# A change to a kernel

A Trainium2 kernel in raw Bass. Each change is traced through the code before it is run; then its result is given, and at the end why.

## The inputs

From the reference program:

~~~python
kernel_name = 'mk_flamingo_gated_d2_seqx_r8_72f58e'
~~~

The reference program's inputs, by name, type and shape:

~~~text
x: float32 [8, 128, 512]
ctx_4096: float32 [8, 128, 512]
mask_SxS2_bk0: bool [128, 128]
g_xattn: float32 [2]
g_ffn: float32 [2]
L0_ffn_lora_A: float32 [8, 16, 512]
L0_ffn_lora_B: float32 [8, 512, 16]
L0_ffn_W: float32 [512, 512]
L0_ffn_bias: float32 [512]
L0_ffn_lora_weights: float32 [8]
L1_xattn_w_q: float32 [512, 512]
L1_xattn_w_k: float32 [128, 512]
L1_xattn_w_v: float32 [128, 512]
L1_xattn_w_out: float32 [512, 512]
L1_ffn_A: float32 [64, 16, 512]
L1_ffn_B: float32 [64, 512, 16]
L1_ffn_Wr: float32 [64, 512]
~~~

## The kernel

This version passes the check below. Parts that the changes do not touch are left out, as marked.

~~~python
from contextlib import ExitStack
import numpy as np
import concourse.bass as bass
from concourse import mybir
F32 = mybir.dt.float32
BF16 = mybir.dt.bfloat16
F32R = mybir.dt.float32r
ALU = mybir.AluOpType
ACT = mybir.ActivationFunctionType
AX = mybir.AxisListType.X
B, S, D = 8, 128, 512
P = 128
C = D // P
PAIRS = B // 2
EPS = 1e-5
DELAYS = 9
TAKEN = -2.0 ** 127
HALF = S // 2
STAND_IN = -1.5 * 2.0 ** 127
FILL = 7
HEADS, GROUPS, DH = 32, 8, 16
HPG = HEADS // GROUPS
PAIRS_G = GROUPS // 2
VW = DH + 1
SLOTS = (0, 1, 0), (0, 0, 1)
TOP_ROW = 3 * 32
STACK = TOP_ROW + 4
EXPERTS, TOPK, RANK = 64, 16, 16
KR = EXPERTS * RANK
KC = KR // P
# ... lines 31 to 56 left out
MATS = list(transform_matrices())
def flamingo_kernel(nc, x, ctx_in, mask, mask_t, gates, w_base, lora_a, lora_b, lora_w, bias, wq, wk, wv, wo,
                    moe_a, moe_b, w_router, mats, parity, out):
    with ExitStack() as st:
        def sb(name, shape, dt=F32):
            return st.enter_context(nc.sbuf_tensor(name, shape, dt))
        def sem(name):
            return st.enter_context(nc.semaphore(name))
        def sems(name):
            return [sem(f"{name}{u}") for u in (0, 1)]
        X = sb("X", [P, B, D])
        stats = sb("stats", [P, B, 2])
        rstd = sb("rstd", [P, B])
        ident = sb("ident", [P, P])[:]
# ... lines 71 to 76 left out
        WQ = sb("WQ", [P, 2, C, D], F32R)
        WK = sb("WK", [P, 2, C, P], F32R)
        WV = sb("WV", [P, 2, C, P], F32R)
        WO = sb("WO", [P, 2, C, D], F32R)
# ... lines 81 to 90 left out
        def sb1(name, shape, dt=F32):
            return early.enter_context(nc.sbuf_tensor(name, shape, dt))
        M = sb1("M", [P, len(MATS), S])
# ... lines 94 to 97 left out
        LA = sb1("LA", [P, D])
        LB = sb1("LB", [P, D])
        lw = sb1("lw", [P, 2])
        BI = sb1("BI", [P, D])
# ... lines 102 to 118 left out
        MA = sb("MA", [P, 2, C, KR], F32R)
        MB = sb("MB", [P, 2, KC, D], F32R)
        WR = sb("WR", [P, 2, C, EXPERTS], F32R)
# ... lines 122 to 125 left out
        qst = sb("qst", [P, 2, PAIRS_G, D], F32R)
        kst = sb("kst", [P, 2, PAIRS_G, 2, S], F32R)
        vx = sb("vx", [P, 2, GROUPS, VW])
        xT3 = xT.rearrange("p u w c n -> p (u w c n)").rearrange("p (c w u n) -> p c w u n", c=C, w=2, u=2)
        att, aT = xn, xT
        ET = sb("ET", [P, 4, HPG, S])
        mx = sb("mx", [P, 2, 2, PAIRS_G, HPG])
        mT = sb("mT", [HEADS, 2, 2, S], F32R)
# ... lines 134 to 140 left out
        q_turn = nc.dram_tensor("q_turn", (P, 2, 2, HPG * S), F32, kind="Internal").ap()
        k_turn = nc.dram_tensor("k_turn", (P, 2, 2, 2 * S), F32, kind="Internal").ap()
        bank = st.enter_context(nc.psum_tensor("bank", [P, 8, D], F32))
# ... lines 144 to 166 left out
        xT_high = [sem(f"xT_high{p}") for p in range(4)]
        xT_low = [sem(f"xT_low{p}") for p in range(4)]
        y_mm = sem("y_mm")
        cT_high, cT_low, q_mm, q_high, q_low, k_mm, v_mm, k_set, k_high, k_low, v_set = (
            sem(n) for n in ("cT_high", "cT_low", "q_mm", "q_high", "q_low", "k_mm", "v_mm", "k_set", "k_high", "k_low", "v_set"))
        ones_set = sem("ones_set")
        stacked, maxima_in = sems("stacked"), sems("maxima_in")
        q_away, k_away = sem("q_away"), sem("k_away")
        score_mm, row_max, mT_mm, mT_high, mT_low = (sem(n) for n in ("score_mm", "row_max", "mT_mm", "mT_high", "mT_low"))
        less_mm, probs, av_mm = (sem(n) for n in ("less_mm", "probs", "av_mm"))
        inv_den, att_set, aT_mm, aT_high, aT_low, o_mm = (
            sem(n) for n in ("inv_den", "att_set", "aT_mm", "aT_high", "aT_low", "o_mm"))
        r_mm, h_mm, r_top, r_less, r_top2, r_less2, r_neg, r_exp, r_kept, r_sum, r_inv, gate_set = (
            sem(n) for n in ("r_mm", "h_mm", "r_top", "r_less", "r_top2", "r_less2", "r_neg", "r_exp",
                             "r_kept", "r_sum", "r_inv", "gate_set"))
        hg_set, hT_mm, hT_high, hT_low, e_mm, stored = (
            sem(n) for n in ("hg_set", "hT_mm", "hT_high", "hT_low", "e_mm", "stored"))
        staged = [(wq, WQ, None, 1.0), (wk, WK, None, 1.0), (wv, WV, None, 1.0), (wo, WO, 2, 1.0)]
        N_ATTN = len(staged)
        staged += [(w_router, WR, None, 1.0)]
        staged += [(moe_a[:, c:c + 2, :], MA[:, :, c:c + 2, :], None, 1.0) for c in range(0, C, 2)]
        staged += [(moe_b[:, c:c + 4, :], MB[:, :, c:c + 4, :], 3, 2.0) for c in range(0, KC, 4)]
        RING, LESS_RING, AV_BANK, SPARE = (0, 1, 2), (3, 4), (5, 6), 7
        STEPS = 2 * GROUPS
        AHEAD = {0: ("x", 0), 1: ("x", 1), 2: ("c", 0), 4: ("c", 1), 6: ("q", 0), 9: ("q", 1), 11: ("k", 0), 13: ("v", 1)}
        AHEAD_BANK = {("x", 0): 0, ("x", 1): 1, ("c", 0): 2, ("c", 1): 0, ("q", 0): 1, ("q", 1): 2, ("k", 0): 0, ("v", 1): 2}
        block = st.enter_context(nc.Block())
        @block.sync
        def _(sp):
            for u in (0, 1):
                for p in range(4):
                    sp.sem_inc(x_new[p][u], 1)
# ... lines 199 to 203 left out
            def both_halves(b, u):
                sp.wait_ge(cyc_out, 2 * b + 2)
                sp.dma_start(B1s[u][HALF + 1:S], B1s[u][1:HALF]).then_inc(cyc_twice[u], 16)
                sp.dma_start(B2s[u][1:HALF], B2s[u][HALF + 1:S]).then_inc(cyc_twice[u], 16)
                sp.dma_start(B2s[u][0:1], ctx_in[b, S - 1:S]).then_inc(cyc_twice[u], 16)
                sp.wait_ge(half_out, 2 * b + 2)
                sp.dma_start(C1s[u][HALF:S], C1s[u][0:HALF]).then_inc(half_twice[u], 16)
                sp.dma_start(C2s[u][0:HALF], C2s[u][HALF:S]).then_inc(half_twice[u], 16)
# ... lines 212 to 217 left out
            for u in (0, 1):
                sp.dma_start(ctx_s[:, u, :], ctx_in[u]).then_inc(ctx_ld[u], 16)
            def stack(pair, after_group):
                sp.wait_ge(q_low, 2 * pair + 2)
                sp.dma_start(q_turn, qp[:].rearrange("p w u j n -> p w u (j n)").bitcast(F32)).then_inc(q_away, 16)
                sp.wait_ge(k_low, pair + 1)
                sp.dma_start(k_turn, kp[:].rearrange("p w u e n -> p w u (e n)").bitcast(F32)).then_inc(k_away, 16)
                sp.wait_ge(q_away, 16 * pair + 16)
                for u in (0, 1):
                    if after_group:
                        after_group(u)
                    for slot, part in enumerate(SLOTS[0]):
                        sp.dma_start(qst[32 * slot:32 * slot + 32, u, :, :].bitcast(F32),
                                     q_turn.rearrange("(r p) w u n -> w u p r n", p=32)[part, u]).then_inc(stacked[u], 16)
                    if u == 0:
                        sp.wait_ge(k_away, 16 * pair + 16)
                    for slot, part in enumerate(SLOTS[1]):
                        sp.dma_start(kst[32 * slot:32 * slot + 32, u, :, :, :].rearrange("p r e n -> p r (e n)").bitcast(F32),
                                     k_turn.rearrange("(r p) w u n -> w u p r n", p=32)[part, u]).then_inc(stacked[u], 16)
            def maxima(i):
                for u in (0, 1):
                    sp.wait_ge(mT_low, 2 * i + u + 1)
                    for e in (0, 1):
                        for part in (0, 1):
                            row = TOP_ROW + 2 * e + part
                            sp.dma_start(qst[row:row + 1, u, :, :].rearrange("p r (j n) -> p (r j) n", j=HPG).bitcast(F32),
                                         mT[16 * e:16 * e + 16, u, part, :].bitcast(F32)).then_inc(maxima_in[u], 16)
            stack(0, None)
            with sp.Fori(0, PAIRS - 1) as i:
                for u in (0, 1):
                    sp.wait_ge(cT_mm[u], i + 1)
                    sp.dma_start(ctx_s[:, u, :], ctx_in[2 * i + u + 2]).then_inc(ctx_ld[u], 16)
                maxima(i)
                stack(i + 1, lambda u: sp.wait_ge(less_mm, STEPS * i + GROUPS * (u + 1)))
            maxima(PAIRS - 1)
            with sp.Fori(0, PAIRS) as i:
                for u in (0, 1):
                    sp.wait_ge(x_new[3][u], i + 2)
                    sp.dma_start(out[2 * i + u], X[:, 2 * i + u, :]).then_inc(stored, 16)
            sp.wait_ge(stored, 16 * B)
        @block.gpsimd
        def _(pool):
# ... lines 260 to 266 left out
            def inverse_std(p, b, u):
                pool.wait_ge(stats_done[p], b + 1)
                pool.wait_ge(consts_set, 5)
                g.tensor_tensor(rstd[:, bass.ds(b, 1)], stats[:, b, 1:2], neg_half[:], ALU.pow).then_inc(rstd_done[p], 1)
# ... lines 271 to 273 left out
            def split(n):
# ... lines 275 to 278 left out
                pool.dma_start(w, src).then_inc(raw_in, 16)
                scales = sum(x[2] is not None for x in staged[:n])
                pool.wait_ge(raw_in, 16 * (n + 1))
                if gate is not None:
# ... lines 283 to 320 left out
        def _(act):
            a = nc.scalar
            act.dma_start(g_in[:], gates).then_inc(gate_in, 16)
            act.dma_start(ident, mats[:, MATS.index("ID"), :]).then_inc(mats_in, 16)
            act.dma_start(mask_u8[:, 0, :], mask).then_inc(mask_in, 16)
            act.dma_start(mask_u8[:, 1, :], mask_t).then_inc(mask_in, 16)
# ... lines 327 to 334 left out
            def copy(dst, src):
                return a.activation(dst, src, ACT.Copy)
            def spectra_out(b, u, i):
                k = 4 * u
                act.wait_ge(cyc_mm, b + 1)
                copy(B1s[u][0:HALF + 1], bank[0:HALF + 1, k + 3, :]).then_inc(cyc_out, 1)
                copy(B2s[u][HALF:S], bank[HALF:S, k + 3, :]).then_inc(cyc_out, 1)
                act.wait_ge(half_mm[u], i + 1)
                copy(C1s[u][0:HALF], bank[0:HALF, k + 1, :]).then_inc(half_out, 1)
                copy(C2s[u][HALF:S], bank[HALF:S, k + 1, :]).then_inc(half_out, 1)
            def weights(b, u):
                k = 4 * u
                act.wait_ge(neg_top, b + 1)
                act.wait_ge(less8, C * b + C)
                for c in range(C):
                    a.activation(expc[:, u, c, :], bank[:, k + 0, c * S:(c + 1) * S], ACT.Exp,
                                 bias=ntop[:, u, c:c + 1]).then_inc(exp_c, 1)
                act.wait_ge(vals_sub, b + 1)
                a.activation(vals[:, u, :, :], vals[:, u, :, :], ACT.Exp).then_inc(vals_exp, 1)
            def weights_turned(b, u):
                act.wait_ge(wt_mm, b + 1)
                copy(wT[:, u, :], bank[:, 4 * u + 2, :]).then_inc(wt_out, 1)
# ... lines 357 to 371 left out
            with act.Fori(0, PAIRS) as i:
                for u in (0, 1):
                    act.wait_ge(xT_mm[1], 2 * i + u + 1)
                    copy(xT2[:, u, 0, :, :], bank[:, 4 + u, :]).then_inc(xT_high[1], 1)
            def ahead_high(pair, item, n):
                o = bank[:, AHEAD_BANK[item, n], :]
                if item == "x":
                    act.wait_ge(xT_mm[2], 2 * pair + n + 1)
                    copy(xT3[:, :, 0, n, :], o.rearrange("p (c n) -> p c n", c=C)).then_inc(xT_high[2], 1)
                elif item == "c":
                    act.wait_ge(cT_mm[n], pair + 1)
                    copy(cT[:, :, 0, n, :], o.rearrange("p (c n) -> p c n", c=C)).then_inc(cT_high, 1)
                elif item == "q":
                    act.wait_ge(q_mm, 2 * pair + n + 1)
                    for u in (0, 1):
                        copy(qp[:, 0, u, 2 * n:2 * n + 2, :],
                             o.rearrange("p (j u n) -> p j u n", j=2, u=2)[:, :, u, :]).then_inc(q_high, 1)
                elif item == "k":
                    act.wait_ge(k_set, 2 * pair + 2)
                    copy(kp[:, 0, :, :, :], kf[:]).then_inc(k_high, 1)
            def minus_maxima(i):
                for u in (0, 1):
                    act.wait_ge(mT_mm, 2 * i + u + 1)
                    a.activation(mT[:, u, 0, :], bank[0:HEADS, SPARE, 0:S], ACT.Copy, scale=-1.0).then_inc(mT_high, 1)
            def attention(i, ahead):
                minus_maxima(i)
                for s in range(STEPS):
                    if s >= 4:
                        act.wait_ge(av_mm, STEPS * i + s - 3)
                    act.wait_ge(less_mm, STEPS * i + s + 1)
                    a.activation(ET[:, s % 4, :, :], bank[:, LESS_RING[s % 2], :], ACT.Exp,
                                 scale=DH ** -0.5).then_inc(probs, 1)
                    if ahead and s in AHEAD:
                        ahead_high(i + 1, *AHEAD[s])
                    if s == 12:
                        act.wait_ge(aT_mm, 2 * i + 1)
                        copy(aT[:, 0, 0, :, :], bank[:, SPARE, :]).then_inc(aT_high, 1)
                act.wait_ge(aT_mm, 2 * i + 2)
                copy(aT[:, 1, 0, :, :], bank[:, SPARE, :]).then_inc(aT_high, 1)
            for item in AHEAD.values():
                ahead_high(0, *item)
            with act.Fori(0, PAIRS - 1) as i:
                attention(i, True)
            attention(PAIRS - 1, False)
            with act.Fori(0, PAIRS) as i:
                for u in (0, 1):
                    b = 2 * i + u
                    act.wait_ge(xT_mm[3], b + 1)
# ... lines 420 to 430 left out
        def _(dve):
            v = nc.vector
            def settle():
                v.memset(tick[:], 0.0)
            def token_stats(p, b, u):
                settle()
                v.bn_stats(bn[:, u, :], X[:, b, :]).then_inc(bn_done[p], 1)
                dve.wait_ge(bn_done[p], b + 1)
                settle()
                v.bn_aggr(mv[:, u, :], bn[:, u, :]).then_inc(mv_done[p], 1)
                dve.wait_ge(mv_done[p], b + 1)
                v.tensor_tensor(stats[:, b, :], mv[:, u, :], zero_eps[:], ALU.add).then_inc(stats_done[p], 1)
            def low(dst, whole, high):
                return v.tensor_tensor(dst, whole, high.bitcast(F32), ALU.subtract)
            def normalise(p, b, u):
                dve.wait_ge(rstd_done[p], b + 1)
                v.tensor_scalar(xn[:, u, :], X[:, b, :], stats[:, b, 0:1], rstd[:, bass.ds(b, 1)],
                                ALU.subtract, ALU.mult).then_inc(normed[p], 1)
# ... lines 449 to 458 left out
            dve.wait_ge(mats_in, 32)
            v.tensor_copy(ident_bf[:], ident).then_inc(ready_bf, 1)
            dve.wait_ge(mask_in, 48)
            v.tensor_scalar(never[:], mask_u8[:], 0.0, TAKEN, ALU.is_equal, ALU.mult).then_inc(ready_bf, 1)
            def correlation_products(b, u, i):
                k = 4 * u
                dve.wait_ge(a_mm, b + 1)
                dve.wait_ge(cyc_twice[u], 48 * i + 48)
                v.tensor_tensor(spec[u][0], bank[:, k + 2, :], B1s[u], ALU.mult).then_inc(corr_prod, 1)
                v.tensor_tensor(spec[u][1], bank[:, k + 2, :], B2s[u], ALU.mult).then_inc(corr_prod, 1)
            def pick_nine(b, u):
# ... lines 470 to 474 left out
                dve.wait_ge(top8, C * b + C)
                v.tensor_scalar(ntop[:, u, :], top9[:, u, :, 0], -1.0, None, ALU.mult).then_inc(neg_top, 1)
                for c in range(C):
                    v.match_replace(less[:, u, 0, c, 0:S], top9[:, u, c, 0:8], corr[:, c, :], TAKEN).then_inc(less8, 1)
# ... lines 479 to 488 left out
            def delay_weights(b, u):
# ... lines 490 to 493 left out
                dve.wait_ge(less9, C * b + C)
                v.tensor_scalar(kept[:, u, :, :], less[:, u, 1, :, 0:S], TAKEN, None, ALU.is_equal).then_inc(kept_mask, 1)
                dve.wait_ge(vals_exp, b + 1)
                v.reduce_sum(vsum[:, u, 0, :], vals[:, u, :, :], AX).then_inc(vals_sum, 1)
                dve.wait_ge(vals_sum, b + 1)
                v.reciprocal(vsum[:, u, 1, :], vsum[:, u, 0, :]).then_inc(inv_sum, 1)
# ... lines 500 to 505 left out
            def delay_products(b, u, i):
                k = 4 * u
                dve.wait_ge(we_mm, b + 1)
                v.tensor_tensor(spec[u][0], bank[:, k + 3, :], B1s[u], ALU.mult).then_inc(spec_prod, 1)
                v.tensor_tensor(spec[u][1], bank[:, k + 3, :], B2s[u], ALU.mult).then_inc(spec_prod, 1)
                dve.wait_ge(wo_mm, b + 1)
                dve.wait_ge(half_twice[u], 32 * i + 32)
                v.tensor_tensor(spec[u][2], bank[:, k + 1, :], C1s[u], ALU.mult).then_inc(spec_prod, 1)
                v.tensor_tensor(spec[u][3], bank[:, k + 1, :], C2s[u], ALU.mult).then_inc(spec_prod, 1)
            def add_delayed(b, u, i):
                dve.wait_ge(inv_mm, b + 1)
                v.scalar_tensor_tensor(X[:, b, :], bank[:, 4 * u, :], tg[:, 0:1], X[:, b, :],
                                       ALU.mult, ALU.add).then_inc(x_new[0][u], 1)
                dve.wait_ge(x_new[0][u], i + 2)
                token_stats(1, b, u)
            def correlate_step(b, u, i, last_steps=False):
                correlation_products(b + 1, 1 - u, i + u)
                if not last_steps:
                    normalise(0, b + 2, u)
                delay_products(b, u, i)
                pick_nine(b + 1, 1 - u)
                delay_weights(b + 1, 1 - u)
                add_delayed(b, u, i)
# ... lines 529 to 541 left out
            def turned_low(b, u):
                dve.wait_ge(xT_high[1], b + 1)
                low(xT2[:, u, 1, :, :], bank[:, 4 + u, :], xT2[:, u, 0, :, :]).then_inc(xT_low[1], 1)
            def add_feed_forward(b, u, i):
                dve.wait_ge(x_bias, b + 1)
                dve.wait_ge(y_mm, b + 1)
                v.tensor_tensor(X[:, b, :], bank[:, 6 + u, :], x_plus_bias[u], ALU.add).then_inc(x_new[1][u], 1)
                dve.wait_ge(x_new[1][u], i + 2)
                token_stats(2, b, u)
# ... lines 551 to 562 left out
            for u in (0, 1):
                v.memset(vx[:, u, :, DH:VW], 1.0).then_inc(ones_set, 1)
                for e in (0, 1):
                    rows = slice(TOP_ROW, STACK)
                    v.tensor_copy(kst[rows, u, :, e, :],
                                  par[rows, 2 + e:3 + e].unsqueeze(2).broadcast_to([4, PAIRS_G, S])).then_inc(ones_set, 1)
            def attended(b, u, half):
                m = bank[:, AV_BANK[half], 0:4 * HPG * VW].rearrange("p (h w) -> p h w", w=VW)
                dve.wait_ge(av_mm, GROUPS * b + 4 * half + 4)
                v.reciprocal(iden[:, half, :], m[:, :, DH]).then_inc(inv_den, 1)
                dve.wait_ge(inv_den, 2 * b + half + 1)
                o = att[:, u, half * 256:(half + 1) * 256].rearrange("p (h w) -> p h w", w=DH)
                v.tensor_tensor(o, m[:, :, 0:DH], iden[:, half, :].unsqueeze(2).broadcast_to([P, 4 * HPG, DH]),
                                ALU.mult).then_inc(att_set, 1)
            def attention_low(i, u):
                dve.wait_ge(aT_high, 2 * i + u + 1)
                low(aT[:, u, 1, :, :], bank[:, SPARE, :], aT[:, u, 0, :, :]).then_inc(aT_low, 1)
            def add_attention(i, u):
                b = 2 * i + u
                dve.wait_ge(o_mm, b + 1)
                v.tensor_tensor(X[:, b, :], bank[:, SPARE, :], X[:, b, :], ALU.add).then_inc(x_new[2][u], 1)
                dve.wait_ge(x_new[2][u], i + 2)
                token_stats(3, b, u)
            def ahead_low(pair, item, n):
                o = bank[:, AHEAD_BANK[item, n], :]
                if item == "x":
                    dve.wait_ge(xT_high[2], 2 * pair + n + 1)
                    low(xT3[:, :, 1, n, :], o.rearrange("p (c n) -> p c n", c=C), xT3[:, :, 0, n, :]).then_inc(xT_low[2], 1)
                elif item == "c":
                    dve.wait_ge(cT_high, 2 * pair + n + 1)
                    low(cT[:, :, 1, n, :], o.rearrange("p (c n) -> p c n", c=C), cT[:, :, 0, n, :]).then_inc(cT_low, 1)
                elif item == "q":
                    dve.wait_ge(q_high, 4 * pair + 2 * n + 2)
                    js = slice(2 * n, 2 * n + 2)
                    for u in (0, 1):
                        last = low(qp[:, 1, u, js, :], o.rearrange("p (j u n) -> p j u n", j=2, u=2)[:, :, u, :],
                                   qp[:, 0, u, js, :])
                    last.then_inc(q_low, 1)
                elif item == "k":
                    dve.wait_ge(k_mm, pair + 1)
                    for e in (0, 1):
                        v.tensor_scalar(kf[:, :, e, :], o[:, 0:2 * S].rearrange("p (u n) -> p u n", u=2), par[:, e:e + 1], None,
                                        ALU.mult).then_inc(k_set, 1)
                    values(pair, 0)
                    dve.wait_ge(k_high, pair + 1)
                    low(kp[:, 1, :, :, :], kf[:], kp[:, 0, :, :, :]).then_inc(k_low, 1)
            def values(pair, u):
                dve.wait_ge(v_mm, 2 * pair + u + 1)
                v.tensor_copy(vx[:, u, :, 0:DH], bank[:, AHEAD_BANK["kv"[u], u], (2 + u) * S:(3 + u) * S]
                              .rearrange("p (g w) -> p g w", w=DH)).then_inc(v_set, 1)
            def row_maxima(b, u):
                for n in range(8):
                    half, r = n // 4, n % 4
                    dve.wait_ge(score_mm, 8 * b + n + 1)
                    v.reduce_max(mx[:, u, :, r, 2 * half:2 * half + 2].rearrange("p e j -> p j e"),
                                 bank[:, RING[n % 3], :].rearrange("p (j e s) -> p j e s", j=2, e=2), AX).then_inc(row_max, 1)
            def maxima_low(b, u):
                dve.wait_ge(mT_high, b + 1)
                v.scalar_tensor_tensor(mT[:, u, 1, :], bank[0:HEADS, SPARE, 0:S], -1.0, mT[:, u, 0, :].bitcast(F32),
                                       ALU.mult, ALU.subtract).then_inc(mT_low, 1)
            def attention(i, ahead):
                row_maxima(2 * i, 0)
                maxima_low(2 * i, 0)
                if ahead:
                    for u in (0, 1):
                        normalise(2, 2 * i + 2 + u, u)
                row_maxima(2 * i + 1, 1)
                maxima_low(2 * i + 1, 1)
                for s in range(STEPS):
                    if ahead and s in AHEAD:
                        ahead_low(i + 1, *AHEAD[s])
                    if s in (5, 9, 13):
                        attended(2 * i + s // 13, s // 13, (s - 5) // 4 % 2)
                    if s == 12:
                        attention_low(i, 0)
                    if s == 15:
                        add_attention(i, 0)
                attended(2 * i + 1, 1, 1)
                if ahead:
                    values(i + 1, 1)
                attention_low(i, 1)
                add_attention(i, 1)
            for u in (0, 1):
                normalise(2, u, u)
            for item in AHEAD.values():
                ahead_low(0, *item)
            values(0, 1)
            with dve.Fori(0, PAIRS - 1) as i:
                attention(i, True)
            attention(PAIRS - 1, False)
            def choose_experts(b, u):
                s = bank[:, 4 * u + 1, 0:EXPERTS]
                dve.wait_ge(r_mm, b + 1)
                settle()
                v.max(rt[:, u, 0, :], s).then_inc(r_top, 1)
                dve.wait_ge(r_top, b + 1)
                v.tensor_scalar(rs[:, u, 0:1], rt[:, u, 0, 0:1], -1.0, None, ALU.mult).then_inc(r_neg, 1)
                v.match_replace(rl[:, u, 0, :], rt[:, u, 0, :], s, TAKEN).then_inc(r_less, 1)
                dve.wait_ge(r_less, b + 1)
# ... lines 662 to 670 left out
                dve.wait_ge(r_kept, b + 1)
                v.reduce_sum(rs[:, u, 1:2], rk[:, u, :], AX).then_inc(r_sum, 1)
                dve.wait_ge(r_sum, b + 1)
                v.reciprocal(rs[:, u, 2:3], rs[:, u, 1:2]).then_inc(r_inv, 1)
                dve.wait_ge(r_inv, b + 1)
                v.tensor_scalar(G[:, u, :], rk[:, u, :], rs[:, u, 2:3], None, ALU.mult).then_inc(gate_set, 1)
                dve.wait_ge(gate_set, b + 1)
                for q in (0, 1):
# ... lines 679 to 683 left out
            with dve.Fori(0, PAIRS) as i:
                for u in (0, 1):
                    normalise(3, 2 * i + u, u)
                for u in (0, 1):
                    dve.wait_ge(xT_high[3], 2 * i + u + 1)
                    low(xT[:, u, 1, :, :], bank[:, 4 * u, :], xT[:, u, 0, :, :]).then_inc(xT_low[3], 1)
                for u in (0, 1):
                    choose_experts(2 * i + u, u)
# ... lines 692 to 700 left out
        def _(pe):
            t = nc.tensor
            def mm(o, l, r, start=True, stop=True):
                return t.matmul(o, l, r, start=start, stop=stop)
            def mm3(o, l, r, start=True, stop=True):
                mm(o, l[0], r[0], start, False)
                mm(o, l[0], r[1], False, False)
                return mm(o, l[1], r[0], False, stop)
            def transposes(o, src):
                for c in range(C):
                    last = t.transpose(o[:, c * P:(c + 1) * P], src[:, c * P:(c + 1) * P], ident)
                return last
            pe.wait_ge(mats_in, 32)
            def spectra(b, u, i, read=None):
                k, c_in = 4 * u, ctx_s[:, u, :]
                pe.wait_ge(ctx_ld[u], 16 * i + 16)
                if read is not None:
                    pe.wait_ge(spec_prod, read)
                mm(bank[:, k + 3, :], mat["FA"], c_in).then_inc(cyc_mm, 1)
                mm(bank[:, k + 1, :], mat["FL"], c_in).then_inc(half_mm[u], 1)
                pe.wait_ge(normed[0], b + 1)
                mm(bank[:, k + 2, :], mat["FA"], xn[:, u, :]).then_inc(a_mm, 1)
            def correlate(b, u, i):
                pe.wait_ge(x_new[0][u], i + 1)
                pe.wait_ge(corr_prod, 2 * b + 2)
                for c in range(C):
                    cs = slice(c * P, (c + 1) * P)
                    mm(bank[:, 4 * u, cs], spec[u][0][:, cs], mat["G1"], stop=False)
                    last = mm(bank[:, 4 * u, cs], spec[u][1][:, cs], mat["G2"], start=False)
                last.then_inc(corr_mm, 1)
            def weight_spectra(b, u):
                k = 4 * u
                pe.wait_ge(w_built, C * b + C)
                for c in range(C):
                    last = t.transpose(bank[:, k + 2, c * P:(c + 1) * P], wts[:, u, c, :], ident)
                last.then_inc(wt_mm, 1)
                pe.wait_ge(cyc_out, 2 * b + 2)
                pe.wait_ge(half_out, 2 * b + 2)
                pe.wait_ge(wt_out, b + 1)
                mm(bank[:, k + 3, :], mat["FA"], wT[:, u, :]).then_inc(we_mm, 1)
                mm(bank[:, k + 1, :], mat["FO"], wT[:, u, :]).then_inc(wo_mm, 1)
            def delayed_sum(b, u):
                for n, name in enumerate(("H1", "H2", "J1", "J2")):
                    pe.wait_ge(spec_prod, 4 * b + n + 1)
                    last = mm(bank[:, 4 * u, :], mat[name], spec[u][n], start=n == 0, stop=n == 3)
                last.then_inc(inv_mm, 1)
            def correlate_step(b, u, i, last_steps=False):
                weight_spectra(b, u)
                correlate(b + 1, 1 - u, i + u)
                if not last_steps:
                    spectra(b + 2, u, i + 1, read=4 * b + 4)
                delayed_sum(b, u)
# ... lines 753 to 766 left out
            def turned(b, u):
                pe.wait_ge(normed[1], b + 1)
                transposes(bank[:, 4 + u, :], xn[:, u, :]).then_inc(xT_mm[1], 1)
            def feed_forward(b, u, i):
                pe.wait_ge(x_new[1][u], i + 1)
                pe.wait_ge(xT_low[1], b + 1)
                for c in range(C):
                    last = mm3(bank[:, 6 + u, :], [xT2[:, u, w, c, :] for w in (0, 1)],
                               [W0p[:, w, c, :] for w in (0, 1)], c == 0, c == C - 1)
                last.then_inc(y_mm, 1)
            pe.wait_ge(x_new[0][1], PAIRS + 1)
            turned(0, 0)
# ... lines 779 to 784 left out
            feed_forward(B - 2, 0, PAIRS - 1)
            feed_forward(B - 1, 1, PAIRS - 1)
            pe.wait_ge(raw_split, N_ATTN)
            pe.wait_ge(ready_bf, 2)
            pe.wait_ge(ones_set, 6)
            attn_rows = slice(0, STACK)
            def ahead_mm(pair, item, n):
                o = bank[:, AHEAD_BANK[item, n], :]
                if item == "x":
                    pe.wait_ge(normed[2], 2 * pair + n + 1)
                    transposes(o, xn[:, n, :]).then_inc(xT_mm[2], 1)
                elif item == "c":
                    pe.wait_ge(ctx_ld[n], 16 * pair + 16 * PAIRS + 16)
                    if n == 1:
                        pe.wait_ge(xT_low[2], 2 * pair + 1)
                    transposes(o, ctx_s[:, n, :]).then_inc(cT_mm[n], 1)
                elif item == "q":
                    pe.wait_ge(xT_low[2], 2 * pair + 2)
                    if n == 1:
                        pe.wait_ge(cT_low, 2 * pair + 1)
                    for j in (0, 1):
                        js = slice((2 * n + j) * P, (2 * n + j + 1) * P)
                        for c in range(C):
                            last = mm3(o[:, j * 2 * S:(j + 1) * 2 * S], [WQ[:, w, c, js] for w in (0, 1)],
                                       [xT3[:, c, w, :, :] for w in (0, 1)], c == 0, c == C - 1)
                    last.then_inc(q_mm, 1)
                elif item == "k":
                    pe.wait_ge(cT_low, 2 * pair + 2)
                    values_mm(o, 0)
                    for c in range(C):
                        last = mm3(o[:, 0:2 * S], [WK[:, w, c, :] for w in (0, 1)], [cT[:, c, w, :, :] for w in (0, 1)],
                                   c == 0, c == C - 1)
                    last.then_inc(k_mm, 1)
                elif item == "v":
                    pe.wait_ge(q_low, 2 * pair + 2)
                    values_mm(o, 1)
            def values_mm(o, u):
                for c in range(C):
                    last = mm3(o[:, (2 + u) * S:(3 + u) * S], [cT[:, c, w, u, :] for w in (0, 1)],
                               [WV[:, w, c, :] for w in (0, 1)], c == 0, c == C - 1)
                last.then_inc(v_mm, 1)
            def scores_for_max(i, u):
                b = 2 * i + u
                pe.wait_ge(stacked[u], 16 * 6 * i + 16 * 6)
                if u == 0:
                    pe.wait_ge(v_set, b + 2)
                for n in range(8):
                    half, r = n // 4, n % 4
                    o = bank[:, RING[n % 3], :]
                    if n >= 3:
                        pe.wait_ge(row_max, 8 * b + n - 2)
                    elif u == 1:
                        pe.wait_ge(row_max, 8 * b)
                    mm(o, ident_bf[:], never[:, 0, :].unsqueeze(1).broadcast_to([P, 4, S]), stop=False)
                    for jl in (0, 1):
                        j = 2 * half + jl
                        last = mm(o[:, jl * 256:(jl + 1) * 256], qst[0:TOP_ROW, u, r, j * P:(j + 1) * P],
                                  kst[0:TOP_ROW, u, r, :, :], False, jl == 1)
                    last.then_inc(score_mm, 1)
            def turned_maxima(i, u):
                b = 2 * i + u
                if u == 0:
                    pe.wait_ge(x_new[2][1], i + 1)
                else:
                    pe.wait_ge(mT_low, b)
                pe.wait_ge(row_max, 8 * b + 8)
                t.transpose(bank[0:HEADS, SPARE, 0:S], mx[:, u, :, :, :].rearrange("p e r j -> p (e r j)"), ident).then_inc(mT_mm, 1)
            def scores_less_max(i, s):
                u, g = s // GROUPS, s % GROUPS
                o = bank[:, LESS_RING[s % 2], :]
                if g == 0:
                    pe.wait_ge(maxima_in[u], 64 * i + 64)
                if s >= 2:
                    pe.wait_ge(probs, STEPS * i + s - 1)
                mm(o, ident_bf[:], never[:, 1, :].unsqueeze(1).broadcast_to([P, HPG, S]), stop=False)
                mm(o, kst[attn_rows, u, g // 2, g % 2, :], qst[attn_rows, u, g // 2, :], False, True).then_inc(less_mm, 1)
            def attend(i, s):
                u, g = s // GROUPS, s % GROUPS
                if u == 1 and g % 4 == 0:
                    pe.wait_ge(att_set, 4 * i + 1 + g // 4)
                pe.wait_ge(probs, STEPS * i + s + 1)
                for j in range(HPG):
                    at = (g % 4 * HPG + j) * VW
                    last = mm(bank[:, AV_BANK[g // 4], at:at + VW], ET[:, s % 4, j, :], vx[:, u, g, :])
                last.then_inc(av_mm, 1)
            def turned_attention(i, u):
                pe.wait_ge(att_set, 4 * i + 2 * u + 2)
                if u == 0:
                    pe.wait_ge(mT_low, 2 * i + 2)
                else:
                    pe.wait_ge(x_new[2][0], i + 2)
                transposes(bank[:, SPARE, :], att[:, u, :]).then_inc(aT_mm, 1)
            def output_projection(i, u):
                pe.wait_ge(aT_low, 2 * i + u + 1)
                for c in range(C):
                    last = mm3(bank[:, SPARE, :], [aT[:, u, w, c, :] for w in (0, 1)], [WO[:, w, c, :] for w in (0, 1)],
                               c == 0, c == C - 1)
                last.then_inc(o_mm, 1)
            def attention(i, ahead):
                for u in (0, 1):
                    scores_for_max(i, u)
                    turned_maxima(i, u)
                for s in range(STEPS):
                    scores_less_max(i, s)
                    if s >= 2:
                        attend(i, s - 2)
                    if ahead and s in AHEAD:
                        ahead_mm(i + 1, *AHEAD[s])
                    if s == 11:
                        turned_attention(i, 0)
                    if s == 14:
                        output_projection(i, 0)
                attend(i, STEPS - 2)
                attend(i, STEPS - 1)
                turned_attention(i, 1)
                output_projection(i, 1)
            for item in AHEAD.values():
                ahead_mm(0, *item)
            with pe.Fori(0, PAIRS - 1) as i:
                attention(i, True)
            attention(PAIRS - 1, False)
            pe.wait_ge(raw_split, len(staged))
            with pe.Fori(0, PAIRS) as i:
                for u in (0, 1):
                    b = 2 * i + u
# ... lines 910 to 912 left out
                for u in (0, 1):
                    b, k = 2 * i + u, 4 * u
                    pe.wait_ge(xT_low[3], b + 1)
                    x_parts = [[xT[:, u, w, c, :] for w in (0, 1)] for c in range(C)]
                    for c in range(C):
                        last = mm3(bank[:, k + 1, 0:EXPERTS], x_parts[c], [WR[:, w, c, :] for w in (0, 1)], c == 0, c == C - 1)
                    last.then_inc(r_mm, 1)
                    for q in (0, 1):
                        for c in range(C):
                            last = mm3(bank[:, k + 2 + q, :], x_parts[c], [MA[:, w, c, q * D:(q + 1) * D] for w in (0, 1)],
                                       c == 0, c == C - 1)
                        last.then_inc(h_mm, 1)
                for u in (0, 1):
                    b, k = 2 * i + u, 4 * u
# ... lines 927 to 930 left out
                for u in (0, 1):
                    b, k = 2 * i + u, 4 * u
                    for c in range(KC):
                        if c % C == 0:
                            pe.wait_ge(hT_low, 2 * b + c // C + 1)
                        last = mm3(bank[:, k + 2, :], [hT[u][:, w, c, :] for w in (0, 1)], [MB[:, w, c, :] for w in (0, 1)],
                                   c == 0, c == KC - 1)
                    last.then_inc(e_mm, 1)
def kernel(x, ctx_4096, mask_SxS2_bk0, g_xattn, g_ffn, L0_ffn_lora_A, L0_ffn_lora_B, L0_ffn_W, L0_ffn_bias,
           L0_ffn_lora_weights, L1_xattn_w_q, L1_xattn_w_k, L1_xattn_w_v, L1_xattn_w_out, L1_ffn_A, L1_ffn_B,
# ... lines 941 to 943 left out
    def rows_by_chunk(w):
        return w.reshape(-1, P, w.shape[-1]).transpose(1, 0, 2)
# ... lines 946 to 968 left out
    for name, a in arrays.items():
        a = np.ascontiguousarray(a)
        ins[f"in_{name}"] = a
        args.append(nc.dram_tensor(f"in_{name}", a.shape, mybir.dt.from_np(a.dtype), kind="ExternalInput").ap())
    out = nc.dram_tensor("out", (B, S, D), F32, kind="ExternalOutput").ap()
# ... lines 974 to 977 left out
~~~

## The check

Each version is built for the chip and then run in the instruction-level simulator with its race detector on. The run must end, and the outputs must be finite and agree with the reference within bounds. A version can fail by a data race, a semaphore race, a deadlock, NaN or inf, wrong values, a read of memory that it has not written, or a refusal by the build. The simulator fills memory that was never written with NaN and refuses most reads of bytes that still belong to an earlier tile.

## Change 1, to the kernel above

~~~diff
--- before.py
+++ after.py
@@ -186,10 +186,16 @@
         staged += [(w_router, WR, None, 1.0)]
         staged += [(moe_a[:, c:c + 2, :], MA[:, :, c:c + 2, :], None, 1.0) for c in range(0, C, 2)]
         staged += [(moe_b[:, c:c + 4, :], MB[:, :, c:c + 4, :], 3, 2.0) for c in range(0, KC, 4)]
-        RING, LESS_RING, AV_BANK, SPARE = (0, 1, 2), (3, 4), (5, 6), 7
+        RING, INPUT_BANK, LESS_RING, AV_BANK, SPARE = (0, 1), 2, (3, 4), (5, 6), 7
+        TURNED_MAX = INPUT_BANK, SPARE
         STEPS = 2 * GROUPS
-        AHEAD = {0: ("x", 0), 1: ("x", 1), 2: ("c", 0), 4: ("c", 1), 6: ("q", 0), 9: ("q", 1), 11: ("k", 0), 13: ("v", 1)}
-        AHEAD_BANK = {("x", 0): 0, ("x", 1): 1, ("c", 0): 2, ("c", 1): 0, ("q", 0): 1, ("q", 1): 2, ("k", 0): 0, ("v", 1): 2}
+        MAX_BANKS = 8
+        MAX_FIRST = 4
+        MAX_STEPS = 0, 1
+        MAX_TURN = 3
+        AHEAD = {1: ("x", 0), 3: ("x", 1), 4: ("c", 0), 6: ("c", 1), 7: ("q", 0), 9: ("q", 1), 11: ("k", 0), 13: ("v", 1)}
+        AHEAD_BANK = {("x", 0): INPUT_BANK, ("x", 1): INPUT_BANK, ("c", 0): INPUT_BANK, ("c", 1): INPUT_BANK,
+                      ("q", 0): RING[0], ("q", 1): RING[1], ("k", 0): INPUT_BANK, ("v", 1): RING[1]}
         block = st.enter_context(nc.Block())
         @block.sync
         def _(sp):
@@ -234,22 +240,23 @@
                     for slot, part in enumerate(SLOTS[1]):
                         sp.dma_start(kst[32 * slot:32 * slot + 32, u, :, :, :].rearrange("p r e n -> p r (e n)").bitcast(F32),
                                      k_turn.rearrange("(r p) w u n -> w u p r n", p=32)[part, u]).then_inc(stacked[u], 16)
-            def maxima(i):
-                for u in (0, 1):
-                    sp.wait_ge(mT_low, 2 * i + u + 1)
-                    for e in (0, 1):
-                        for part in (0, 1):
-                            row = TOP_ROW + 2 * e + part
-                            sp.dma_start(qst[row:row + 1, u, :, :].rearrange("p r (j n) -> p (r j) n", j=HPG).bitcast(F32),
-                                         mT[16 * e:16 * e + 16, u, part, :].bitcast(F32)).then_inc(maxima_in[u], 16)
+            def maxima(i, u):
+                sp.wait_ge(mT_low, 2 * i + u + 1)
+                for e in (0, 1):
+                    for part in (0, 1):
+                        row = TOP_ROW + 2 * e + part
+                        sp.dma_start(qst[row:row + 1, u, :, :].rearrange("p r (j n) -> p (r j) n", j=HPG).bitcast(F32),
+                                     mT[16 * e:16 * e + 16, u, part, :].bitcast(F32)).then_inc(maxima_in[u], 16)
             stack(0, None)
+            maxima(0, 0)
             with sp.Fori(0, PAIRS - 1) as i:
                 for u in (0, 1):
                     sp.wait_ge(cT_mm[u], i + 1)
                     sp.dma_start(ctx_s[:, u, :], ctx_in[2 * i + u + 2]).then_inc(ctx_ld[u], 16)
-                maxima(i)
+                maxima(i, 1)
                 stack(i + 1, lambda u: sp.wait_ge(less_mm, STEPS * i + GROUPS * (u + 1)))
-            maxima(PAIRS - 1)
+                maxima(i + 1, 0)
+            maxima(PAIRS - 1, 1)
             with sp.Fori(0, PAIRS) as i:
                 for u in (0, 1):
                     sp.wait_ge(x_new[3][u], i + 2)
@@ -389,18 +396,18 @@
                 elif item == "k":
                     act.wait_ge(k_set, 2 * pair + 2)
                     copy(kp[:, 0, :, :, :], kf[:]).then_inc(k_high, 1)
-            def minus_maxima(i):
-                for u in (0, 1):
-                    act.wait_ge(mT_mm, 2 * i + u + 1)
-                    a.activation(mT[:, u, 0, :], bank[0:HEADS, SPARE, 0:S], ACT.Copy, scale=-1.0).then_inc(mT_high, 1)
+            def minus_maxima(i, u):
+                act.wait_ge(mT_mm, 2 * i + u + 1)
+                a.activation(mT[:, u, 0, :], bank[0:HEADS, TURNED_MAX[u], 0:S], ACT.Copy, scale=-1.0).then_inc(mT_high, 1)
             def attention(i, ahead):
-                minus_maxima(i)
                 for s in range(STEPS):
                     if s >= 4:
                         act.wait_ge(av_mm, STEPS * i + s - 3)
                     act.wait_ge(less_mm, STEPS * i + s + 1)
                     a.activation(ET[:, s % 4, :, :], bank[:, LESS_RING[s % 2], :], ACT.Exp,
                                  scale=DH ** -0.5).then_inc(probs, 1)
+                    if s == MAX_TURN:
+                        minus_maxima(i, 1)
                     if ahead and s in AHEAD:
                         ahead_high(i + 1, *AHEAD[s])
                     if s == 12:
@@ -408,8 +415,11 @@
                         copy(aT[:, 0, 0, :, :], bank[:, SPARE, :]).then_inc(aT_high, 1)
                 act.wait_ge(aT_mm, 2 * i + 2)
                 copy(aT[:, 1, 0, :, :], bank[:, SPARE, :]).then_inc(aT_high, 1)
+                if ahead:
+                    minus_maxima(i + 1, 0)
             for item in AHEAD.values():
                 ahead_high(0, *item)
+            minus_maxima(0, 0)
             with act.Fori(0, PAIRS - 1) as i:
                 attention(i, True)
             attention(PAIRS - 1, False)
@@ -582,7 +592,8 @@
                 dve.wait_ge(o_mm, b + 1)
                 v.tensor_tensor(X[:, b, :], bank[:, SPARE, :], X[:, b, :], ALU.add).then_inc(x_new[2][u], 1)
                 dve.wait_ge(x_new[2][u], i + 2)
-                token_stats(3, b, u)
+                if u == 0:
+                    token_stats(3, b, u)
             def ahead_low(pair, item, n):
                 o = bank[:, AHEAD_BANK[item, n], :]
                 if item == "x":
@@ -610,25 +621,26 @@
                 dve.wait_ge(v_mm, 2 * pair + u + 1)
                 v.tensor_copy(vx[:, u, :, 0:DH], bank[:, AHEAD_BANK["kv"[u], u], (2 + u) * S:(3 + u) * S]
                               .rearrange("p (g w) -> p g w", w=DH)).then_inc(v_set, 1)
-            def row_maxima(b, u):
-                for n in range(8):
+            def row_maxima(b, u, banks):
+                for n in banks:
                     half, r = n // 4, n % 4
-                    dve.wait_ge(score_mm, 8 * b + n + 1)
+                    dve.wait_ge(score_mm, MAX_BANKS * b + n + 1)
                     v.reduce_max(mx[:, u, :, r, 2 * half:2 * half + 2].rearrange("p e j -> p j e"),
-                                 bank[:, RING[n % 3], :].rearrange("p (j e s) -> p j e s", j=2, e=2), AX).then_inc(row_max, 1)
+                                 bank[:, RING[n % 2], :].rearrange("p (j e s) -> p j e s", j=2, e=2), AX).then_inc(row_max, 1)
             def maxima_low(b, u):
                 dve.wait_ge(mT_high, b + 1)
-                v.scalar_tensor_tensor(mT[:, u, 1, :], bank[0:HEADS, SPARE, 0:S], -1.0, mT[:, u, 0, :].bitcast(F32),
+                v.scalar_tensor_tensor(mT[:, u, 1, :], bank[0:HEADS, TURNED_MAX[u], 0:S], -1.0, mT[:, u, 0, :].bitcast(F32),
                                        ALU.mult, ALU.subtract).then_inc(mT_low, 1)
             def attention(i, ahead):
-                row_maxima(2 * i, 0)
-                maxima_low(2 * i, 0)
+                row_maxima(2 * i + 1, 1, range(MAX_FIRST))
                 if ahead:
                     for u in (0, 1):
                         normalise(2, 2 * i + 2 + u, u)
-                row_maxima(2 * i + 1, 1)
-                maxima_low(2 * i + 1, 1)
                 for s in range(STEPS):
+                    if s in MAX_STEPS:
+                        row_maxima(2 * i + 1, 1, range(MAX_FIRST + 2 * s, MAX_FIRST + 2 * s + 2))
+                    if s == MAX_TURN:
+                        maxima_low(2 * i + 1, 1)
                     if ahead and s in AHEAD:
                         ahead_low(i + 1, *AHEAD[s])
                     if s in (5, 9, 13):
@@ -636,17 +648,26 @@
                     if s == 12:
                         attention_low(i, 0)
                     if s == 15:
+                        if ahead:
+                            values(i + 1, 1)
                         add_attention(i, 0)
                 attended(2 * i + 1, 1, 1)
                 if ahead:
-                    values(i + 1, 1)
+                    row_maxima(2 * i + 2, 0, (0, 1))
                 attention_low(i, 1)
+                if ahead:
+                    row_maxima(2 * i + 2, 0, range(2, MAX_BANKS))
                 add_attention(i, 1)
+                if ahead:
+                    maxima_low(2 * i + 2, 0)
+                token_stats(3, 2 * i + 1, 1)
             for u in (0, 1):
                 normalise(2, u, u)
             for item in AHEAD.values():
                 ahead_low(0, *item)
             values(0, 1)
+            row_maxima(0, 0, range(MAX_BANKS))
+            maxima_low(0, 0)
             with dve.Fori(0, PAIRS - 1) as i:
                 attention(i, True)
             attention(PAIRS - 1, False)
@@ -788,20 +809,24 @@
             pe.wait_ge(ready_bf, 2)
             pe.wait_ge(ones_set, 6)
             attn_rows = slice(0, STACK)
-            def ahead_mm(pair, item, n):
+            def ahead_mm(pair, item, n, after_maxima=None):
                 o = bank[:, AHEAD_BANK[item, n], :]
                 if item == "x":
                     pe.wait_ge(normed[2], 2 * pair + n + 1)
+                    if n == 1:
+                        pe.wait_ge(xT_low[2], 2 * pair + 1)
+                    elif after_maxima is not None:
+                        pe.wait_ge(mT_low, after_maxima)
                     transposes(o, xn[:, n, :]).then_inc(xT_mm[2], 1)
                 elif item == "c":
                     pe.wait_ge(ctx_ld[n], 16 * pair + 16 * PAIRS + 16)
-                    if n == 1:
-                        pe.wait_ge(xT_low[2], 2 * pair + 1)
+                    if n == 0:
+                        pe.wait_ge(xT_low[2], 2 * pair + 2)
+                    else:
+                        pe.wait_ge(cT_low, 2 * pair + 1)
                     transposes(o, ctx_s[:, n, :]).then_inc(cT_mm[n], 1)
                 elif item == "q":
                     pe.wait_ge(xT_low[2], 2 * pair + 2)
-                    if n == 1:
-                        pe.wait_ge(cT_low, 2 * pair + 1)
                     for j in (0, 1):
                         js = slice((2 * n + j) * P, (2 * n + j + 1) * P)
                         for c in range(C):
@@ -823,18 +848,19 @@
                     last = mm3(o[:, (2 + u) * S:(3 + u) * S], [cT[:, c, w, u, :] for w in (0, 1)],
                                [WV[:, w, c, :] for w in (0, 1)], c == 0, c == C - 1)
                 last.then_inc(v_mm, 1)
-            def scores_for_max(i, u):
+            def scores_for_max(i, u, banks):
                 b = 2 * i + u
-                pe.wait_ge(stacked[u], 16 * 6 * i + 16 * 6)
-                if u == 0:
-                    pe.wait_ge(v_set, b + 2)
-                for n in range(8):
+                for n in banks:
                     half, r = n // 4, n % 4
-                    o = bank[:, RING[n % 3], :]
-                    if n >= 3:
-                        pe.wait_ge(row_max, 8 * b + n - 2)
+                    o = bank[:, RING[n % 2], :]
+                    if n == 0:
+                        pe.wait_ge(stacked[u], 16 * 6 * i + 16 * 6)
+                        if u == 0:
+                            pe.wait_ge(v_set, b + 2)
+                    if n >= 2:
+                        pe.wait_ge(row_max, MAX_BANKS * b + n - 1)
                     elif u == 1:
-                        pe.wait_ge(row_max, 8 * b)
+                        pe.wait_ge(row_max, MAX_BANKS * b)
                     mm(o, ident_bf[:], never[:, 0, :].unsqueeze(1).broadcast_to([P, 4, S]), stop=False)
                     for jl in (0, 1):
                         j = 2 * half + jl
@@ -843,12 +869,11 @@
                     last.then_inc(score_mm, 1)
             def turned_maxima(i, u):
                 b = 2 * i + u
-                if u == 0:
+                if u == 1:
                     pe.wait_ge(x_new[2][1], i + 1)
-                else:
-                    pe.wait_ge(mT_low, b)
-                pe.wait_ge(row_max, 8 * b + 8)
-                t.transpose(bank[0:HEADS, SPARE, 0:S], mx[:, u, :, :, :].rearrange("p e r j -> p (e r j)"), ident).then_inc(mT_mm, 1)
+                pe.wait_ge(row_max, MAX_BANKS * b + MAX_BANKS)
+                t.transpose(bank[0:HEADS, TURNED_MAX[u], 0:S],
+                            mx[:, u, :, :, :].rearrange("p e r j -> p (e r j)"), ident).then_inc(mT_mm, 1)
             def scores_less_max(i, s):
                 u, g = s // GROUPS, s % GROUPS
                 o = bank[:, LESS_RING[s % 2], :]
@@ -874,32 +899,47 @@
                 else:
                     pe.wait_ge(x_new[2][0], i + 2)
                 transposes(bank[:, SPARE, :], att[:, u, :]).then_inc(aT_mm, 1)
-            def output_projection(i, u):
+            def output_projection(i, u, chunks=range(C)):
                 pe.wait_ge(aT_low, 2 * i + u + 1)
-                for c in range(C):
+                for c in chunks:
                     last = mm3(bank[:, SPARE, :], [aT[:, u, w, c, :] for w in (0, 1)], [WO[:, w, c, :] for w in (0, 1)],
                                c == 0, c == C - 1)
-                last.then_inc(o_mm, 1)
+                if C - 1 in chunks:
+                    last.then_inc(o_mm, 1)
             def attention(i, ahead):
-                for u in (0, 1):
-                    scores_for_max(i, u)
-                    turned_maxima(i, u)
+                scores_for_max(i, 1, range(MAX_FIRST))
                 for s in range(STEPS):
+                    if s in MAX_STEPS:
+                        scores_for_max(i, 1, range(MAX_FIRST + 2 * s, MAX_FIRST + 2 * s + 2))
                     scores_less_max(i, s)
                     if s >= 2:
                         attend(i, s - 2)
+                    if s == MAX_TURN:
+                        turned_maxima(i, 1)
                     if ahead and s in AHEAD:
-                        ahead_mm(i + 1, *AHEAD[s])
+                        ahead_mm(i + 1, *AHEAD[s], after_maxima=2 * i + 1)
                     if s == 11:
                         turned_attention(i, 0)
                     if s == 14:
                         output_projection(i, 0)
                 attend(i, STEPS - 2)
                 attend(i, STEPS - 1)
+                if ahead:
+                    scores_for_max(i + 1, 0, (0, 1))
                 turned_attention(i, 1)
-                output_projection(i, 1)
+                if ahead:
+                    scores_for_max(i + 1, 0, (2, 3))
+                output_projection(i, 1, range(C // 2))
+                if ahead:
+                    scores_for_max(i + 1, 0, (4, 5))
+                output_projection(i, 1, range(C // 2, C))
+                if ahead:
+                    scores_for_max(i + 1, 0, (6, 7))
+                    turned_maxima(i + 1, 0)
             for item in AHEAD.values():
                 ahead_mm(0, *item)
+            scores_for_max(0, 0, range(MAX_BANKS))
+            turned_maxima(0, 0)
             with pe.Fori(0, PAIRS - 1) as i:
                 attention(i, True)
             attention(PAIRS - 1, False)
~~~

### Trace

1. The hunks, in order.
- Constants: RING shrinks to banks 0 and 1. Bank 2 becomes INPUT_BANK. TURNED_MAX is bank 2 for u=0 and bank 7 for u=1. AHEAD steps and AHEAD_BANK are renumbered.
- sync: `maxima(i, u)` is split per u. `maxima(0, 0)` runs before the loop and `maxima(i + 1, 0)` ends each trip; `maxima_in`, `mT_low` and qst rows 96..99 are touched.
- scalar: `minus_maxima(i, u)` runs at s=3 for u=1, and at the end for the next pair's u=0.
- vector: `token_stats(3, ...)` for u=1 goes last; `row_maxima` takes a bank list; `maxima_low` moves; `values(i + 1, 1)` moves from after `attended(2 * i + 1, 1, 1)` to s=15.
- tensor: `ahead_mm` waits are changed; `scores_for_max` takes a list and is spread out; `turned_maxima` changes banks; `output_projection` is split in chunks.

2. Ring of two. For n>=2 the write waits `row_max, MAX_BANKS * b + n - 1`. Bank n%2 last held n-2, whose maximum is increment number 8b+n-1. With b=0, n=2 needs 1 and n=7 needs 6, both right. For u=1 and n<2 the wait is 8b, so all of u=0's maxima are read. For u=0 and n<2, banks 0 and 1 last held q0 and v1. `stacked[0]` follows `q_low`, and `v_set >= b + 2` follows the read of v1. Both banks are free.

3. Does q0 at s=7 overwrite scores not yet read? PE has passed `turned_maxima(i, 1)` at s=3, which waits row_max 8b+8 with b=2i+1. So banks 0 and 1 are drained before q0 and q1. The v product at s=13 in bank 1 waits `q_low, 2 * pair + 2`, which covers q1's last read.

4. Bank 2. x0 at s=1 waits `mT_low, after_maxima` = 2i+1, after both readers of the turned maxima (`mT_low` follows `mT_high`). x1 waits xT_low 2·pair+1, c0 waits 2·pair+2, c1 waits cT_low 2·pair+1, and k waits cT_low 2·pair+2. Each new write therefore follows the previous subtraction. `turned_maxima(i+1, 0)` follows the v_set wait and `stacked[0]`, which descends from k_low, k_high and k_set. K and the u=0 values are out of the bank by then.

5. Bank 7 at s=3: `pe.wait_ge(x_new[2][1], i + 1)` covers `add_attention(i-1, 1)`. `turned_attention(i, 0)` at s=11 waits mT_low 2i+2. Splitting `output_projection` leaves `start` at c=0 and `stop` at c=3, while the interposed scores go to banks 0 and 1. The Trainium skill confines the first matmul's clear to its own bank, so the sum in bank 7 survives.

6. mT, mx and qst. ACT rewrites mT[:, 0] for i+1 after mT_mm 2i+3; PE reached that after waiting `maxima_in[0]` 64i+64 at s=0, so the old DMA has read it. For u=1 the wait at s=8 of the trip before does the same. `maxima(i + 1, 0)` comes after stack's `less_mm` 16i+8 wait, when qst's u=0 readers are through. DVE rewrites mx only after `maxima_low` of its former use, which implies the transpose finished. The counts of mT_mm, mT_high and mT_low keep the order (0,0), (0,1), (1,0), ....

7. Could the queues lock? Trip 0: SP's `maxima(0, 0)` needs mT_low 1, which DVE gives before its loop. PE s=0 needs maxima_in[0] 64. At s=3 PE turns, ACT copies after its s=3 exponential, and DVE subtracts; none needs a later step. At s=8 maxima_in[1] needs mT_low 2. At the tail PE scores banks 0 and 1, DVE reduces them after `attended(2i+1, 1, 1)`, PE turns att, and DVE runs `attention_low`. Then PE's scores (2,3) need only row_max 8b+1 and 8b+2, already given. Scores (4,5) and (6,7) pair with DVE's remaining list. `stacked[0]` needs less_mm 16i+8, issued long before. No cycle appears, and the last trip skips all ahead work.

8. The moved `values(i + 1, 1)`. It writes `vx[:, u, :, 0:DH]` with u=1, all eight groups, after only `dve.wait_ge(v_mm, 2 * pair + u + 1)`, which is 2i+4. Who still reads vx[:, 1]? `attend(i, s)` reads `vx[:, u, g, :]` with u=1 for s=8..15. On PE the trip does `attend(i, s - 2)` and then `ahead_mm`, so at s=13 the v product is issued after `attend(i, 11)`. `attend(i, 12)` comes at s=14, `attend(i, 13)` at s=15, and 14 and 15 after the loop. These read groups 4 to 7 of vx[:, 1].

9. What else has DVE waited for by s=15? At s=13 it ran `attended(2i+1, 1, 0)`, whose wait is `av_mm` at 8(2i+1)+4 = 16i+12, so attends 0..11 only. At s=12 `attention_low(i, 0)` waits aT_high, from PE's s=11. `add_attention(i, 0)` waits o_mm 2i+1, issued at PE s=14, but it stands after `values` and would still cover only attend 12. For i=0: DVE holds av_mm 12 and v_mm 4, while attends 12..15 are not ordered before its write.

10. Does the reverse order hold through some PE wait? Attends 12..15 wait on `probs` and, at g=4 (s=12), on `att_set` 4i+2, none of which follows the new values. The next v_set wait is in `scores_for_max(i + 1, 0, (0, 1))`, after attend 15. Before the move, `attended(2 * i + 1, 1, 1)` stood first with `av_mm` 16i+16, and that was the line that closed it. The move removes that cover. The reads and the write share columns 0..15 of groups 4..7 in SBUF, and nothing orders them.

11. The u=0 counterpart: `values(pair, 0)` at s=11 follows k_mm, which PE issues after attend 9, and u=0's attends end at 7. It is ordered. `token_stats(3)` for u=1 still follows its x_new wait and keeps order b.

12. The deciding lines are all printed; the partly omitted routines do not bear on vx. Banks, counts and progress hold. The one fault is the write of vx[:, 1] for pair i+1 beside the reads for pair i, already in trip 0. The missing order is certain on every schedule; wrong numbers would follow only if the write lands first. The forecast is a data race.

Verdict before the run: it fails with a data race (chance of passing: 4 in 100).

### Result

The version failed with a data race.

~~~text
RaceCondition: Single-core race (core 0)
WRITE(vx) without proper synchronization with prior op READ(vx) which is PE instruction #636, but this WRITE is only synchronized with PE instructions through #630.
Prior Instruction I-2737 :  PE Matmult out=[dt.float32@bank_set+3123:[[4096, 128], [1, 17]]] in=[dt.float32@vx_set+204:[[272, 128], [1, 17]], dt.float32@ET_set+384:[[2048, 128], [1, 128]]] start_tensor_calc=True stop_tensor_calc=True tile_size=(128, 128) tile_position=(0, 0)  update:S[av_mm]++1
Current Instruction I-1667 : DVE TensorCopy wait:S[v_mm]>=R[DVE_tmp_1607] out=[dt.float32@vx_set+136:[[272, 128], [17, 8], [1, 16]]] in=[dt.float32@bank_set+896:[[4096, 128], [1, 128]]]  update:S[v_set]++1
~~~

## Trying a fix

Steps 8 to 10 found it. The read `vx_set+204` is group 4 of u=1, the last matmul of `attend(0, 12)`, PE #636; the DVE write's `v_mm` wait reaches only #630. The `values` call must again follow the `av_mm` wait of `attended(2 * i + 1, 1, 1)`.

~~~diff
--- before.py
+++ after.py
@@ -649,9 +649,8 @@
                         attention_low(i, 0)
                     if s == 15:
-                        if ahead:
-                            values(i + 1, 1)
                         add_attention(i, 0)
                 attended(2 * i + 1, 1, 1)
                 if ahead:
+                    values(i + 1, 1)
                     row_maxima(2 * i + 2, 0, (0, 1))
                 attention_low(i, 1)
~~~

The `av_mm` count 16i+16 puts every attend of the trip before the write. PE issues attends 14 and 15 before `scores_for_max(i + 1, 0, (0, 1))` waits for `v_set` 2i+4, and DVE gives that count before `row_maxima`, so no cycle arises. Bank 1 stays guarded by the same wait, and the order of `v_set` is unchanged. A second race hidden behind the first remains the main risk. Chance of passing: 88 in 100.

The patched version passed the check.

The run confirms that `values` belongs behind `attended(2 * i + 1, 1, 1)`, whose `av_mm` wait now orders the whole trip's attends before the write; it is a cure, not run on a chip. The patch gives up the change's early place for `values` at s=15. By the code, a wait for `av_mm` 16i+16 in front of it there would also do, at the price of holding back `add_attention(i, 0)`.

## Why change 1 failed

The deciding rule, from the Trainium skill's architecture page, is that engines run in parallel and unsynchronised access to the same memory is a real hazard. Before the change, the `av_mm` wait inside `attended(2 * i + 1, 1, 1)` stood in front of `values` and covered PE's last reads of `vx`; a wait for the new product alone does not. A chip could feed the next pair's values to this pair's attention (not run).

The trace in hindsight. Steps 8 and 9 decided it, and both hold. Recounted, `GROUPS * b + 4 * half + 4` with b=2i+1 gives 16i+12 for half 0 and 16i+16 for half 1, and `2 * pair + u + 1` with pair=i+1 and u=1 gives 2i+4. Step 10's check of the reverse order also holds. The patched version keeps the ring of two and the scheduling of banks 2 and 7 from steps 2 to 7, so the doubts closed there are settled for the simulator only.

To carry over. When a write to a buffer is moved earlier on one engine, list the waits it used to stand behind and check that those left in front still cover the last read by the other engine; a wait for the new data's producer covers only reads that are ordered before that producer.
